# A change to a kernel

A Trainium2 kernel in raw Bass. Each change is traced through the code before it is run; then its result is given, and at the end why.

## The inputs

The reference program's inputs, by name, type and shape:

~~~text
x: float32 [4, 512, 512]
ctx_2048: float32 [4, 1024, 512]
g_xattn: float32 [1]
g_ffn: float32 [1]
L0_xattn_wq: float32 [512, 512]
L0_xattn_bq: float32 [512]
L0_xattn_wkv: float32 [1024, 512]
L0_xattn_bkv: float32 [1024]
L0_xattn_wp: float32 [512, 512]
L0_xattn_bp: float32 [512]
L0_ffn_gate_w: float32 [512, 1536]
L0_ffn_up_w: float32 [512, 1536]
L0_ffn_down_w: float32 [1536, 512]
L0_ffn_gate_scale: float32 [1536]
L0_ffn_up_scale: float32 [1536]
L0_ffn_down_scale: float32 [512]
~~~

## The kernel

This version passes the check below. Parts that the changes do not touch are left out, as marked.

~~~python
from contextlib import ExitStack
import numpy as np
import concourse.bass as bass
from concourse import mybir
ALU = mybir.AluOpType
ACT = mybir.ActivationFunctionType
AX = mybir.AxisListType
F32 = mybir.dt.float32
F16 = mybir.dt.float16
BF16 = mybir.dt.bfloat16
U16 = mybir.dt.uint16
P = 128
B, N, C = 4, 512, 512
M = 1024
H, DH = 16, 32
F = 1536
HG = P // DH
G = H // HG
CT, NT, MT, FT = C // P, N // P, M // P, F // P
# ... lines 20 to 28 left out
EARLY_V = ["V0", "V1", "V2"]
A_SEQ0 = (K_SEQ0 + TURNED + EARLY_V + [f"Q{c}" for c in range(CT)]
          + [f"V{m}" for m in range(len(EARLY_V), MT)])
A_BANK = {n: HEAD_RING[k % 6] for k, n in enumerate(A_SEQ0[:-MT + len(EARLY_V)])}
A_BANK.update({f"V{m}": FREE_RING[m % 4] for m in range(len(EARLY_V), MT)})
# ... lines 34 to 43 left out
D_BANK.update({n: FREE_RING[k % 4] for k, n in enumerate(WIDE)})
D_BANK_LAST = {n: k % 8 for k, n in enumerate(D_SEQ_LAST)}
def quads(g, a=0, b=2 * NT):
    return [("Q", g, i) for i in range(a, b)]
def pairs(g, a=0, b=4 * NT):
    return [("P", g, i) for i in range(a, b)]
PARTS = 2 * NT
DIFFS = [("D", g, i) for g in range(G) for i in range(PARTS)]
def rest(n):
    return [("R",) + DIFFS[n][1:]] + DIFFS[n + 1:n + 2]
STEPS0 = {"V3": [DIFFS[:1], rest(0)], "V4": [rest(1), rest(2)], "V5": [rest(3), rest(4)],
          "V6": [rest(5), rest(6), rest(7)], "V7": [[], [("S", 0, 0)], rest(8)]}
LEAD0 = rest(9)
# ... lines 57 to 63 stand in the diff
K_STEPS = {f"K{n}": [s] for n, s in zip(range(2, 8), quads(0, 0, 6))}
GU_LIST = quads(0, 6, 8) + quads(1, 0, 1) + [("S", 0, 0)] + quads(1, 1) + quads(2, 0, 1)
GU_STEPS = {f"GU{2 * i}": [s] for i, s in enumerate(GU_LIST)}
DOWN_BESIDE = (2, 8)
DOWN_LIST = [("S", 1, 0)] + quads(2, 1)
DOWN_STEPS = {f"DOWN{t}": DOWN_LIST[2 * t:2 * t + 2] for t in range(NT)}
UNIT_STEPS = {u: [s] for u, s in enumerate([("S", 2, 0)] + pairs(3), 1)}
UNIT_STEPS[4 * NT + 3] = [("S", 3, 0)]
UNIT_LISTS = [UNIT_LIST0] + [[s for u in sorted(UNIT_STEPS) for s in UNIT_STEPS[u]]] * (B - 1)
AHEAD_UNITS = ((3, 5, 7, 18, 20) + tuple(range(22, 30)), tuple(range(1, 6)) + tuple(range(8, 25)))
AHEAD = {**K_STEPS, **GU_STEPS, **DOWN_STEPS}
STREAM0 = [s for n in A_SEQ0 for part in STEPS0.get(n, []) for s in part] + LEAD0 + UNIT_LIST0
assert [s for s in STREAM0 if s[0] == "D"] == DIFFS
STREAM0 = [s for s in STREAM0 if s[0] in "RSW"]
STREAM = [s for n in WIDE for s in AHEAD.get(n, [])] + [s for u in range(G * MT) for s in UNIT_STEPS.get(u, [])]
FULLS, FULL_AT, FREE_BEFORE, FREE_AFTER, PREVIOUS = 0, {}, {}, {}, {}
_frees, _before = 0, None
for _b in range(B):
    for _s in (STREAM0 if _b == 0 else STREAM):
        FULLS += _s[0] != "W"
        FULL_AT[_b, _s], FREE_BEFORE[_b, _s], PREVIOUS[_b, _s] = FULLS, _frees, _before
        _frees += {"Q": 2, "P": 1, "R": 1, "S": 0, "W": 0}[_s[0]]
        FREE_AFTER[_b, _s] = _frees
        _before = (_b, _s)
REDUCES = 4 * NT
assert _frees == G * PARTS + (B - 1) * G * REDUCES
UNITS = G * MT
P_SLOTS = 8
ADDED, ADDED_LAST = (0, 2, 4, 6), (0, 1, 2, 3, 4, 5)
POOL_ADDS = (G - 1) * len(ADDED) * HG
# ... lines 94 to 107 stand in the diff
DVE_LOW = 2 * CT
DVE_WQ = DVE_LOW + 14
DVE_WP = DVE_WQ
DVE_SETUP = DVE_WP + 18
def a_count(name):
    return A_SEQ0.index(name) + 1
def a_free_count(name):
    return sum(n[0] not in "SX" for n in A_SEQ0[:A_SEQ0.index(name) + 1])
def hi_count(b, name):
    return b * len(HI_SEQ) + (HI_SEQ0 if b == 0 else HI_SEQ).index(name) + 1
def by_dve(name):
    return name[:2] not in ("OQ", "GU", "SX", "XT")
D_FREES = sum(map(by_dve, D_SEQ))
# ... lines 121 to 124 left out
def d_free_count(b, name):
    seq = d_seq(b)
    return b * D_FREES + sum(map(by_dve, seq[:seq.index(name) + 1]))
# ... lines 128 to 139 left out
def added(b, u):
    g, t = divmod(u, MT)
    return b > 0 and t in (ADDED if g < G - 1 else ADDED_LAST)
def pool_adds(b, u, j):
    g, t = divmod(u, MT)
    return (b - 1) * POOL_ADDS + (g * len(ADDED) + ADDED.index(t)) * HG + j + 1
def dve_adds(b, u, j):
    return (b - 1) * DVE_ADDS + ADDED_LAST.index(u % MT) * HG + j + 1
# ... lines 148 to 153 left out
def pair_count(b, u, j):
    return b * 2 * UNITS + 2 * u + j // 2 + 1
class Steps:
    def __init__(self, eng, sem):
        self.eng, self.sem, self.n = eng, sem, 0
    def mark(self, ins):
        ins.then_inc(self.sem, 1)
        self.n += 1
        return self.n
    def wait(self, n):
        self.eng.wait_ge(self.sem, n)
def build(nc, ctxT, x, wq, wkvT, wp, gate_w, up_w, down_w, bqT, bkT, bv, bp, gsT, usT, ds,
          g_x, g_f, out):
    with ExitStack() as ctx:
        def sb(name, shape, dt=F32):
            return ctx.enter_context(nc.sbuf_tensor(name, shape, dt))
        def sem(name):
            return ctx.enter_context(nc.semaphore(name))
# ... lines 172 to 189 left out
        bq_c = sb("bq_c", [P, CT])
        bk_c = sb("bk_c", [P, CT])
        gs_c = sb("gs_c", [P, FT])
        us_c = sb("us_c", [P, FT])
        g_c = sb("g_c", [P, 2])
        tg_c = sb("tg_c", [P, 2])
        sw_q = sb("sw_q", [P, CT])
        sw_p = sb("sw_p", [P, CT])
        small = sb("small", [P, 64])
        minus = sb("minus", [P, 64], F16)
        sx_in = sb("sx_in", [P, NT])
        table = sb("table", [P, 1])
        cf = sb("cf", [P, CT, CTX_CHUNK])
# ... lines 203 to 212 stand in the diff
        xs = sb("xs", [P, NT, C])
        xq = sb("xq", [P, NT, C], BF16)
        crow = sb("crow", [HG, 2, N], F16)
        mx = sb("mx", [P, 2, NT, 2, HG])
        cm = sb("cm", [P, NT, HG])
        st6 = sb("st6", [P, NT, 6])
        mv = sb("mv", [P, NT, 2])
        rstd = sb("rstd", [P, NT])
        am = sb("am", [P, NT])
        sx = sb("sx", [P, NT])
        rs = sb("rs", [P, NT])
        rden = sb("rden", [P, NT, H])
        diag = cf[:, :, :].rearrange("p c m -> p (c m)")
# ... lines 226 to 245 left out
        down = acc[:, 0:2, :]
        kept = (r1[:, 10:12, :], fus)
        f2 = r1[:, :, :].rearrange("p a n -> p (a n)").bitcast(F16).rearrange(
            "p (s t n) -> p s t n", s=2, t=FT)
        wst = w_up[:, :, :].rearrange("p c f -> p (c f)").bitcast(F32)[:, 0:CT * C].rearrange("p (t c) -> p t c", t=CT)
        wrows = w_down[:, 0:CT, :].bitcast(BF16)
        wdiag = w_down[:, CT:CT + 2, :].rearrange("p a n -> p (a n)").bitcast(F32)
        wkst = vv[:, :, :].rearrange("p (c a) n -> p c (a n)", c=CT)
        cst = r1[:, 0:8, :].rearrange("p (c a) n -> p c (a n)", c=CT)
        gates_in = sem("gates_in")
        biases_in, minus_in, wq_turned = sem("biases_in"), sem("minus_in"), sem("wq_turned")
        consts_in, wq_in, wp_in, wv_in = sem("consts_in"), sem("wq_in"), sem("wp_in"), sem("wv_in")
        wk_in = [sem(f"wk_in{c}") for c in range(CT)]
        c0_in, c0_in_last, ctx0_low = [sem(f"c0_in{c}") for c in range(CT)], sem("c0_in_last"), sem("ctx0_low")
        rows_ready, wv_low, xr_ready, x_copied = (
# ... lines 261 to 267 stand in the diff
        ctx_hi_done, ctx_ready = sem("ctx_hi_done"), sem("ctx_ready")
        xs_in, xn_ready, x_in, x_biased, stored, x_done = (
            sem("xs_in"), sem("xn_ready"), sem("x_in"), sem("x_biased"), sem("stored"), sem("x_done"))
        a_full, a_free, a_hi, qt_ready = sem("a_full"), sem("a_free"), sem("a_hi"), sem("qt_ready")
        dve_step, var_ready, rstd_ready = sem("dve_step"), sem("var_ready"), sem("rstd_ready")
        xq_ready, diag_ready, oy_ready, oq_ready, oqt_copied, x2_ready = (
            sem("xq_ready"), sem("diag_ready"), sem("oy_ready"), sem("oq_ready"), sem("oqt_copied"), sem("x2_ready"))
        stack_in = [sem("stack_in0"), sem("stack_in1")]
        m_full, m_free, cm_ready, crow_ready = sem("m_full"), sem("m_free"), sem("cm_ready"), sem("crow_ready")
        kdiff_ready, diff_full, diff_kept = sem("kdiff_ready"), sem("diff_full"), sem("diff_kept")
        s_full, exp_done, p_used = sem("s_full"), sem("exp_done"), sem("p_used")
        p_pool, p_dve, acc_read = sem("p_pool"), sem("p_dve"), sem("acc_read")
        o_full, o_out, den_out = sem("o_full"), sem("o_out"), sem("den_out")
        d_full, d_free, x2_hi, silu_done, fu_ready, f_hi, f_ready = (
            sem("d_full"), sem("d_free"), sem("x2_hi"), sem("silu_done"), sem("fu_ready"),
            sem("f_hi"), sem("f_ready"))
# ... lines 284 to 286 left out
        w_steps, w_at = [], {}
        def gate_steps(name, src, dst):
            rows = src.rearrange("(c p) f -> p c f", p=P)
            for c in range(CT):
                for k in range(F // WCH):
                    w_at[name, c, k] = len(w_steps)
                    w_steps.append((rows[:, c, k * WCH:(k + 1) * WCH], dst[:, c, k * WCH:(k + 1) * WCH]))
        def down_steps(tiles):
            rows = down_w.rearrange("(c p) f -> p c f", p=P)
            for c in tiles:
                w_at["down", c] = len(w_steps)
                w_steps.append((rows[:, c, :], w_down[:, c, :]))
# ... lines 299 to 302 left out
        assert len(w_steps) == W_STEPS
        block = ctx.enter_context(nc.Block())
        @block.sync
        def _(sp):
            wkv_rows = wkvT.rearrange("(c p) o -> p c o", p=P)
            for c in range(CT):
                sp.dma_start(wkst[:, c, 0:C], wkv_rows[:, c, 0:C]).then_inc(wk_in[c], 16)
            sp.dma_start(xs[:, :, :], x[0].rearrange("(t p) c -> p t c", p=P)).then_inc(xs_in, 16)
            sp.dma_start(cst[:, :, 512:M], ctxT[0].rearrange("(c p) m -> p c m", p=P)[:, :, 512:M]
                         ).then_inc(c0_in_last, 16)
            sp.dma_start(wst, wq.rearrange("(t p) c -> p t c", p=P)).then_inc(wq_in, 16)
            sp.dma_start(wkst[:, :, C:2 * C], wkv_rows[:, :, C:2 * C]).then_inc(wv_in, 16)
            for dst, src in ((gs_c[:, :], gsT), (us_c[:, :], usT),
# ... lines 316 to 321 stand in the diff
            sp.wait_ge(rows_ready, CT)
            sp.dma_start(wst, wp.rearrange("(t p) c -> p t c", p=P)).then_inc(wp_in, 16)
            def stack(dst_of, sources, g):
                for dst4, src in enumerate(sources):
                    for j in range(HG):
                        sp.dma_start(dst_of[dst4 * DH:(dst4 + 1) * DH, g % 2, j, :],
                                     src[j * DH:(j + 1) * DH, g, :]).then_inc(stack_in[g % 2], 16)
            def shift_row(b, g):
                sp.wait_ge(crow_ready, b * G + g + 1)
                sp.dma_start(qst[96:97, g % 2, :, :], crow[0:HG, g % 2, :]).then_inc(stack_in[g % 2], 16)
            def load_x(b):
                sp.dma_start(xs[:, :, :], x[b].rearrange("(t p) c -> p t c", p=P)).then_inc(xs_in, 16)
            def load_residual(b):
                sp.dma_start(xres[:, :, :], x[b].rearrange("(t p) c -> p t c", p=P)).then_inc(x_in, 16)
            for g in range(2):
                sp.wait_ge(a_free, a_free_count(f"K{2 * g + 1}"))
# ... lines 338 to 354 stand in the diff
                    sp.wait_ge(d_free, d_free_count(b, "K1"))
                    stack(kst, (khi, khi, klo), 0)
                    sp.wait_ge(d_free, d_free_count(b, "K3"))
                    stack(kst, (khi, khi, klo), 1)
                    shift_row(b + 1, 0)
                    sp.wait_ge(fu_ready, (b + 1) * FT)
                    stack(qst, (qhi, qlo, qhi), 1)
                    if b + 2 < B:
                        sp.wait_ge(d_full, d_full_count(b, f"GU{2 * FT - 1}"))
                        load_x(b + 2)
                    shift_row(b + 1, 1)
                rows = out[b].rearrange("(t p) c -> p t c", p=P)
                for t in range(NT):
                    sp.wait_ge(x_done, b * NT + t + 1)
                    sp.dma_start(rows[:, t, :], xres[:, t, :]).then_inc(stored, 16)
                if b < B - 1:
                    sp.wait_ge(stored, (b + 1) * NT * 16)
                    load_residual(b + 1)
            sp.wait_ge(stored, B * NT * 16)
        @block.gpsimd
        def _(pool):
# ... lines 376 to 389 left out
            def chunk_buffer(b, c):
                rows = acc[:, 2:4, :].rearrange("p a (c m) -> p a c m", c=CT)
                return (cf, rows[:, 1], rows[:, 0])[c % CHUNK_BUFFERS[b]]
            def load_ctx(b, c):
                pool.dma_start(chunk_buffer(b, c)[:, :, :], ctxT[b].rearrange("(c p) m -> p c m", p=P)[
                    :, :, c * CTX_CHUNK:(c + 1) * CTX_CHUNK]).then_inc(ctx_in[c % 3], 16)
            def split_ctx(b, c):
                n = (b - 1) * CHUNKS + c + 1
                pool.wait_ge(ctx_in[c % 3], ((b - 1) * len(range(c % 3, CHUNKS, 3)) + c // 3 + 1) * 16)
                cf = chunk_buffer(b, c)
                cols = slice(c * CTX_CHUNK, (c + 1) * CTX_CHUNK)
                nc.gpsimd.tensor_tensor(ctx_hi[:, :, cols], cf[:, :, :],
                                        zero[:, 0:1].unsqueeze(2).broadcast_to([P, CT, CTX_CHUNK]),
                                        ALU.add).then_inc(ctx_hi_done, 1)
                pool.wait_ge(ctx_hi_done, n)
                nc.gpsimd.tensor_tensor(ctx_lo[:, :, cols], cf[:, :, :], ctx_hi[:, :, cols],
                                        ALU.subtract).then_inc(ctx_ready, 1)
                pool.wait_ge(ctx_ready, n)
# ... lines 408 to 436 stand in the diff
                                        ALU.subtract).then_inc(wv_low, 1)
            def residual_bias(b):
                pool.wait_ge(x_in, (b + 1) * 16)
                for t in range(NT):
                    nc.gpsimd.tensor_tensor(xres[:, t, :], xres[:, t, :], bp_bc[:, :], ALU.add).then_inc(x_biased, 1)
            def chunk(b, c):
                split_ctx(b, c)
# ... lines 444 to 467 stand in the diff
                        continue
                    g, t = divmod(u, MT)
                    if u == 0:
                        pool.wait_ge(x_done, b * NT)
                    elif t == ADDED[0]:
                        pool.wait_ge(acc_read, (b - 1) * (G - 1) + g)
                    for j in range(HG):
                        i = u * HG + j
                        pool.wait_ge(exp_done, pair_count(b, u, j))
                        if t != ADDED[0]:
                            pool.wait_ge(p_pool, pool_adds(b, u, j) - HG)
                        other = zero[:, 0:1].broadcast_to([P, N]) if t == ADDED[0] else acc[:, j, :]
                        nc.gpsimd.tensor_tensor(acc[:, j, :], prob[:, i % P_SLOTS, :], other,
                                                ALU.add).then_inc(p_pool, 1)
                    if u == ADDED[2] and b < B - 1:
                        inverse_deviation(variance_of_x(b + 1))
                residual_bias(b)
            for b in range(B):
                if b == 0:
                    first_units()
                else:
                    add_units(b)
                inverse_deviation(variance_of_x2(b))
                ahead = b + 2 < B
                if ahead:
                    pool.wait_ge(d_full, d_full_count(b, "K7"))
# ... lines 494 to 501 stand in the diff
                    if ahead and i in CHUNKS_BY_GATES[b]:
                        chunk(b + 2, CHUNKS_BY_GATES[b].index(i))
                for c in range(len(CHUNKS_BY_GATES[b]) if ahead else CHUNKS, CHUNKS):
                    chunk(b + 2, c)
        @block.scalar
        def _(act):
            for c in range(CT):
                act.dma_start(cst[:, c, 0:512], ctxT[0][c * P:(c + 1) * P, 0:512]).then_inc(c0_in[c], 16)
            act.wait_ge(gates_in, 2 * 16)
            nc.scalar.activation(tg_c[:, :], g_c[:, :], ACT.Tanh).then_inc(act_setup, 1)
            for c in range(CT):
                act.wait_ge(wk_in[c], 16)
# ... lines 514 to 530 left out
            def k_half(full, count, bank_no, n):
                ct, half = divmod(n, 2)
                act.wait_ge(full, count)
                nc.scalar.activation(khi[:, ct, half * 512:(half + 1) * 512], bank(bank_no),
                                     ACT.Identity, bias=bk_c[:, ct:ct + 1]).then_inc(a_hi, 1)
            def first_k_halves(names):
                for name in names:
                    k_half(a_full, a_count(name), A_BANK[name], int(name[1:]))
# ... lines 539 to 552 left out
            x_turned(a_full, a_count, lambda name: A_BANK[name])
# ... lines 554 to 575 left out
            act.wait_ge(act_setup, 1)
            nc.scalar.activation(bp_bc[:, :], bp_bc[:, :], ACT.Copy, scale=tg_c[:, 0:1]).then_inc(act_setup, 1)
            nc.scalar.activation(ds_bc[:, :], ds_bc[:, :], ACT.Copy, scale=tg_c[:, 1:2]).then_inc(act_setup, 1)
            def projection_weights(u):
                if u in WP_ROWS:
                    half = WP_ROWS.index(u)
                    integer_rows(DVE_WP, range(2 * half, 2 * half + 2))
                if ("W", 0, 0) in UNIT_ENDS0.get(u, []):
                    act.wait_ge(pe_setup, 2)
                    for half in range(2):
                        nc.scalar.copy(wpT[:, 2 * half:2 * half + 2, :], bank(step_bank(0, ("W", 0, 0)) + half, dt=BF16).rearrange(
                            "p (c n) -> p c n", c=2)).then_inc(act_setup, 1)
                if ("W", 1, 0) in UNIT_ENDS0.get(u, []):
                    act.wait_ge(pe_setup, 3)
                    nc.scalar.activation(swp_bc[:, :], bank(step_bank(0, ("W", 1, 0))), ACT.Copy,
                                         scale=tg_c[:, 0:1]).then_inc(act_setup, 1)
            act.wait_ge(pool_setup, 3)
            for b in range(B):
                nc.scalar.activation(table[:, :], zero[:, :], ACT.Exp)
                for u in range(UNITS):
                    g, t = divmod(u, MT)
                    if u >= 2:
                        act.wait_ge(p_used, b * UNITS + u - 1)
                    for j in range(0, HG, 2):
                        if u >= 2 and added(b, u - 2):
                            if u - 2 < (G - 1) * MT:
# ... lines 602 to 617 left out
                act.wait_ge(p_used, (b + 1) * UNITS)
# ... lines 619 to 621 left out
                if b < B - 1:
# ... lines 623 to 625 left out
                    act.wait_ge(ctx_ready, (b + 1) * CHUNKS)
# ... lines 627 to 658 left out
                        f_split(i - 1)
                f_split(FT - 1)
        @block.vector
        def _(dve):
            step = Steps(dve, dve_step)
            setup = [0]
            def chain(ins, wait=True):
                ins.then_inc(dve_setup, 1)
                setup[0] += 1
                if wait:
                    dve.wait_ge(dve_setup, setup[0])
            def quantise_weight(dst_scale):
                tiles = range(CT)
# ... lines 672 to 686 stand in the diff
                        n = step.mark(nc.vector.tensor_reduce(am[:, t:t + 1], src[:, t, :], AX.X, ALU.max,
                                                              apply_absolute_value=True))
                    yield
                step.wait(n)
                n = step.mark(nc.vector.tensor_scalar(sx[:, :], am[:, :], 1.0 / 127.0, 1e-8, ALU.mult, ALU.max))
                step.wait(n)
                step.wait(step.mark(nc.vector.reciprocal(rs[:, :], sx[:, :])))
            def scaled(src, tiles):
                return [step.mark(nc.vector.tensor_scalar(src[:, t, :], src[:, t, :], rs[:, t:t + 1], 127.0,
                                                          ALU.mult, ALU.min)) for t in tiles]
            def raised(src, tiles, after):
                for t, n in zip(tiles, after):
                    step.wait(n)
                    yield nc.vector.tensor_scalar(src[:, t, :], src[:, t, :], -127.0, ROUND, ALU.max, ALU.add)
            def moments(src, halves=(range(NT),), after=None):
                for part in halves:
# ... lines 703 to 706 left out
                    yield
# ... lines 708 to 712 left out
                nc.vector.tensor_scalar(mv[:, :, 1], mv[:, :, 1], EPS, None, ALU.add).then_inc(var_ready, 1)
            def normalised(dst, src, tiles=range(NT)):
                return [nc.vector.tensor_scalar(dst[:, t, :], src[:, t, :], mv[:, t, 0:1], rstd[:, t:t + 1],
                                                ALU.subtract, ALU.mult) for t in tiles]
# ... lines 717 to 719 left out
            def scale_diagonals():
                for t in range(NT):
                    nc.vector.tensor_scalar(diag[:, t * P:(t + 1) * P], identf[:, :], sx_in[:, t:t + 1], None,
                                            ALU.mult).then_inc(diag_ready, 1)
            def x_ahead(n):
                halves = (range(0, 2), range(2, NT)) if n == 1 else [range(t, t + 1) for t in range(NT)]
                dve.wait_ge(xs_in, (n + 1) * 16)
                yield from moments(xs, halves)
                yield
                dve.wait_ge(rstd_ready, variance_of_x(n))
                for part in halves:
                    for ins in normalised(xs, xs, part):
                        ins.then_inc(xn_ready, 1)
                    yield
                dve.wait_ge(xn_ready, (n + 1) * NT)
                yield from scales(xs, sx_in, halves)
                ends = {}
                for part in halves:
                    ends.update(zip(part, scaled(xs, part)))
                    yield
                for part in (halves if n == 1 else (range(NT),)):
                    for ins in raised(xs, part, [ends[t] for t in part]):
                        ins.then_inc(xr_ready, 1)
                        if n > 1:
                            yield
                    if n == 1:
                        yield
            def k_low(b, n, bank_no, free):
                ct, half = divmod(n, 2)
                cols = slice(half * 512, (half + 1) * 512)
                dve.wait_ge(a_hi, hi_count(b, f"K{n}"))
                nc.vector.scalar_tensor_tensor(out=klo[:, ct, cols], in0=bank(bank_no),
                                               scalar=bk_c[:, ct:ct + 1], in1=khi[:, ct, cols],
                                               op0=ALU.add, op1=ALU.subtract).then_inc(free, 1)
            def q_scaled(n, src):
                nc.vector.scalar_tensor_tensor(
                    out=qt[:, n % 2, :], in0=src, scalar=sw_q[:, n:n + 1], in1=sx_bc,
                    op0=ALU.mult, op1=ALU.mult).then_inc(qt_ready, 1)
            def q_low(b, n, free):
                dve.wait_ge(a_hi, hi_count(b, f"Q{n}"))
                nc.vector.scalar_tensor_tensor(out=qlo[:, n, :], in0=qt[:, n % 2, :], scalar=bq_c[:, n:n + 1],
                                               in1=qhi[:, n, :], op0=ALU.add, op1=ALU.subtract).then_inc(free, 1)
            def key_difference(g):
                dve.wait_ge(a_hi, hi_count(0, f"K{2 * g + 1}"))
                nc.vector.tensor_tensor_reduce(kdiff[:, g % 2, :], khi[:, g, 0:512], khi[:, g, 512:1024], 0.5, -3.0e38,
                                               ALU.subtract, ALU.max, small[:, 9 + g:10 + g]).then_inc(kdiff_ready, 1)
            def maxima(b, steps):
                for s in steps:
# ... lines 768 to 780 left out
                    if kind == "Q":
                        t, half = divmod(i, 2)
# ... lines 783 to 786 left out
                    elif kind == "R":
                        n = g * PARTS + i
                        dve.wait_ge(diff_kept, n + 1)
                        for k in range(2):
                            j = 2 * (i % 2) + k
                            ins = nc.vector.tensor_tensor_reduce(
                                kept[n % 2][:, k, :], bank(PAIR + k), kept[n % 2][:, k, :], 1.0, -3.0e38, ALU.add,
# ... lines 794 to 800 left out
                    if i == {"Q": 2 * NT, "P": 4 * NT, "R": UNITS}[kind] - 1:
# ... lines 802 to 804 left out
            for c in range(CT):
                dve.wait_ge(split_hi, 2 * c + 1)
                chain(nc.vector.tensor_tensor(wkv_lo[:, c, 0:C], wkst[:, c, 0:C], wkv_hi[:, c, 0:C], ALU.subtract), False)
                dve.wait_ge(split_hi, 2 * c + 2)
                chain(nc.vector.tensor_tensor(ctx_lo[:, c, 0:512], cst[:, c, 0:512], ctx_hi[:, c, 0:512],
                                              ALU.subtract), False)
# ... lines 811 to 833 left out
            first_lows(K_SEQ0[7:])
            whole(wq_parts)
            assert setup[0] == DVE_WQ, setup[0]
            def projection_weights():
                dve.wait_ge(wp_in, 16)
                yield from quantise_weight(sw_p)
                for t in range(CT):
                    chain(nc.vector.tensor_scalar(wdiag[:, t * P:(t + 1) * P], identf[:, :], sw_p[:, t:t + 1], None,
                                                  ALU.mult), False)
                assert setup[0] == DVE_SETUP, setup[0]
            w_next = [0]
            def w_magnitudes():
                k = w_next[0]
# ... lines 847 to 861 stand in the diff
            wp_parts = projection_weights()
            dve.wait_ge(consts_in, 5 * 16)
            for n in range(len(EARLY_V)):
                v_tile(a_full, a_count(f"V{n}"), A_BANK[f"V{n}"], a_free, n)
            key_difference(0)
            dve.wait_ge(x_copied, 1)
            for n in range(CT):
                if n >= 2:
                    dve.wait_ge(a_free, a_free_count(f"Q{n - 2}"))
                dve.wait_ge(a_full, a_count(f"Q{n}"))
                q_scaled(n, bank(A_BANK[f"Q{n}"]))
                if n >= 1:
                    q_low(0, n - 1, a_free)
            q_low(0, CT - 1, a_free)
            key_difference(1)
            for n in range(len(EARLY_V), MT):
# ... lines 878 to 883 stand in the diff
                ahead = x_ahead(b + 1) if not last else None
                for u in range(UNITS):
                    g, t = divmod(u, MT)
                    maxima(b, (UNIT_STEPS if b else UNIT_STEPS0).get(u, []))
                    if b == 0 and u in WP_UNITS:
                        next(wp_parts, None)
                    if not last and u in AHEAD_UNITS[b > 0]:
                        next(ahead, None)
                    if b == 0:
                        maxima(0, UNIT_ENDS0.get(u, []))
                    if g == G - 1 and added(b, u):
                        if t == ADDED_LAST[0]:
                            dve.wait_ge(acc_read, b * (G - 1))
                        for j in range(HG):
                            i = u * HG + j
                            dve.wait_ge(exp_done, pair_count(b, u, j))
                            if t == ADDED_LAST[0]:
                                nc.vector.tensor_copy(acc[:, j, :], prob[:, i % P_SLOTS, :]).then_inc(p_dve, 1)
                            else:
                                dve.wait_ge(p_dve, dve_adds(b, u, j) - HG)
                                nc.vector.tensor_tensor(acc[:, j, :], acc[:, j, :], prob[:, i % P_SLOTS, :],
                                                        ALU.add).then_inc(p_dve, 1)
                    for _ in range(W_UNITS[u] if b == 0 else 0):
                        w_magnitudes()
                if not last:
                    assert next(ahead, "end") == "end"
                def next_v(*tiles):
                    for mt in tiles:
                        if not last:
                            v_tile(d_full, d_full_count(b, f"V{mt}"), d_bank(b, f"V{mt}"), d_free, mt)
# ... lines 914 to 921 left out
                for t in range(NT):
                    name = f"O{t}"
                    dve.wait_ge(d_full, d_full_count(b, name))
                    nc.vector.tensor_tensor(onrm[:, t, :].rearrange("p (h d) -> p h d", h=H),
                                            bank(d_bank(b, name)).rearrange("p (h d) -> p h d", h=H),
                                            rden[:, t, :].unsqueeze(2).broadcast_to([P, H, DH]),
                                            ALU.mult).then_inc(d_free, 1)
# ... lines 929 to 936 left out
                for t in range(NT):
# ... lines 938 to 941 left out
                    nc.vector.scalar_tensor_tensor(out=tmp[:, t % 2, :], in0=bank(d_bank(b, name)),
                                                   scalar=sx[:, t:t + 1], in1=swp_bc[:, :],
                                                   op0=ALU.mult, op1=ALU.mult).then_inc(d_free, 1)
                    dve.wait_ge(d_free, d_free_count(b, name))
                    x1_steps.append(step.mark(nc.vector.tensor_tensor(xres[:, t, :], xres[:, t, :], tmp[:, t % 2, :],
                                                                      ALU.add)))
                whole(moments(xres, after=x1_steps))
                next_v(5, 6)
                dve.wait_ge(rstd_ready, variance_of_x2(b))
                for ins in normalised(x2, xres):
                    ins.then_inc(x2_ready, 1)
                next_v(7)
                for c in range(CT):
                    dve.wait_ge(x2_hi, b * CT + c + 1)
                    nc.vector.tensor_tensor(x2T[:, 1, c, :], bank(d_bank(b, f"X2T{c}")), x2T[:, 0, c, :],
                                            ALU.subtract).then_inc(d_free, 1)
# ... lines 958 to 960 left out
                        name = f"Q{n}"
                        dve.wait_ge(d_full, d_full_count(b, name))
                        if n >= 2:
                            dve.wait_ge(d_free, d_free_count(b, f"Q{n - 2}"))
                        q_scaled(n, bank(d_bank(b, name)))
                        if n >= 1:
                            q_low(b + 1, n - 1, d_free)
                    q_low(b + 1, CT - 1, d_free)
                    for n in range(8):
                        maxima(b + 1, AHEAD.get(f"K{n}", []))
                        k_low(b + 1, n, d_bank(b, f"K{n}"), d_free)
                for i in range(FT):
# ... lines 973 to 980 stand in the diff
                        dve.wait_ge(f_ready, b * FT + i - 1)
                    nc.vector.scalar_tensor_tensor(out=fus[:, i % 2, :], in0=bank(d_bank(b, name)),
                                                   scalar=us_c[:, i:i + 1], in1=tmp[:, i % 2, :],
                                                   op0=ALU.mult, op1=ALU.mult).then_inc(fu_ready, 1)
                if b == 0:
                    dve.wait_ge(w_done, W_STEPS)
                for t in range(NT):
                    name = f"DOWN{t}"
                    if not last:
                        maxima(b + 1, AHEAD.get(name, []))
                    dve.wait_ge(d_full, d_full_count(b, name))
                    if t >= 2:
                        dve.wait_ge(x_done, b * NT + t - 1)
                    nc.vector.tensor_tensor(down[:, t % 2, :], bank(d_bank(b, name)), ds_bc[:, :],
                                            ALU.mult).then_inc(d_free, 1)
                    dve.wait_ge(d_free, d_free_count(b, name))
                    nc.vector.tensor_tensor(xres[:, t, :], xres[:, t, :], down[:, t % 2, :], ALU.add).then_inc(x_done, 1)
        @block.tensor
        def _(pe):
            def turn(out, blocks, last=None):
# ... lines 1001 to 1003 left out
                if last is not None:
# ... lines 1005 to 1011 left out
            def pair(out, terms, last, between=()):
# ... lines 1013 to 1020 left out
                assert not between
# ... lines 1022 to 1026 left out
            def k_product(out, n, full, between=()):
                ct, half = divmod(n, 2)
# ... lines 1029 to 1041 left out
            def difference(s):
# ... lines 1043 to 1052 left out
                else:
                    pe.wait_ge(a_free, a_free_count(f"V{MT - 1}"))
# ... lines 1055 to 1060 left out
            def maxima(b, s):
# ... lines 1062 to 1068 left out
                if before is None:
# ... lines 1070 to 1072 left out
                elif before[1][0] == "W":
                    pe.wait_ge(act_setup, 5 + before[1][1])
# ... lines 1075 to 1079 left out
                if kind == "W" and g == 0:
# ... lines 1081 to 1083 left out
                if kind == "W":
# ... lines 1085 to 1104 left out
                elif kind == "Q":
                    t, half = divmod(i, 2)
# ... lines 1107 to 1115 left out
            def scores(b, u, j):
                g, t = divmod(u, MT)
# ... lines 1118 to 1125 left out
                else:
                    pe.wait_ge(a_free, a_free_count(f"V{MT - 1}"))
# ... lines 1128 to 1131 left out
            def values(b, u):
                g, t = divmod(u, MT)
                if u == 0:
                    pe.wait_ge(m_free, FREE_BEFORE[b, next(s for s in UNIT_LISTS[b] if s[0] in "PRS")])
                    if b == 0:
                        pe.wait_ge(diff_kept, sum(step_bank(0, s) == DIFF for s in DIFFS))
# ... lines 1138 to 1140 left out
                for j in range(HG):
                    h = g * HG + j
                    mm = nc.tensor.matmul(ps[j * DH:(j + 1) * DH, O_BANK, :],
                                          vv[:, t, h * DH:(h + 1) * DH], prob[:, (u * HG + j) % P_SLOTS, :],
                                          start=(t == 0), stop=(t == MT - 1))
                if t == MT - 1:
# ... lines 1147 to 1149 left out
            def sums(b, u):
                if added(b, u):
                    return
                g = u // MT
                for j in range(HG):
                    mm = nc.tensor.matmul(ps[j * DH:(j + 1) * DH, DEN_BANK, :], esel[:, g, :],
                                          prob[:, (u * HG + j) % P_SLOTS, :],
                                          start=(u == (0 if b == 0 else 1)), stop=(u == UNITS - 1))
                mm.then_inc(p_used, 1)
            def totals(b, g):
# ... lines 1160 to 1163 left out
                for j in range(HG):
                    mm = nc.tensor.matmul(ps[j * DH:(j + 1) * DH, DEN_BANK, :], esel[:, g, :], acc[:, j, :],
# ... lines 1166 to 1174 left out
            def k_paced(name, high, low):
                ct, half = divmod(int(name[1:]), 2)
# ... lines 1177 to 1186 left out
                mm.then_inc(a_full, 1)
# ... lines 1188 to 1190 left out
            for k, name in enumerate(K_SEQ0):
# ... lines 1192 to 1196 left out
                else:
                    k_product(bank(A_BANK[name]), int(name[1:]), a_full)
            def first_v(n):
                name = f"V{n}"
                a_wait(name)
                v_product(bank(A_BANK[name]), n, a_full, [lambda part=part: [maxima(0, s) for s in part]
# ... lines 1203 to 1205 left out
            scales_product(bank(A_BANK["SX"]), a_full)
            pe.wait_ge(xq_ready, NT)
            for n in range(CT):
                a_wait(f"XT{n}")
                turn_x(A_BANK[f"XT{n}"], n, a_full)
            pe.wait_ge(wv_low, CT)
            for n in range(len(EARLY_V)):
                if n == len(EARLY_V) - 1:
# ... lines 1214 to 1218 left out
            for n in range(CT):
                a_wait(f"Q{n}")
                q_product(bank(A_BANK[f"Q{n}"]), n, a_full)
            for n in range(len(EARLY_V), MT):
# ... lines 1223 to 1227 left out
            for b in range(B):
                last = b == B - 1
                for u in range(UNITS):
                    g, t = divmod(u, MT)
                    beside = list(UNIT_STEPS.get(u, []) if b else UNIT_ENDS0.get(u, []))
# ... lines 1233 to 1249 left out
                values(b, UNITS - 1)
                if b > 0:
                    totals(b, G - 1)
                sums(b, UNITS - 1)
                for name in d_seq(b):
# ... lines 1255 to 1260 left out
                    if before is None:
# ... lines 1262 to 1270 left out
                    if kind == "V":
                        if n == 0:
                            pe.wait_ge(ctx_ready, (b + 1) * CHUNKS)
# ... lines 1274 to 1306 left out
                    elif kind == "GU":
                        i, k = divmod(n, 2)
                        if n == 0:
                            pe.wait_ge(d_free, d_free_count(b, f"X2T{CT - 1}"))
                        if b == 0 and i % (WCH // P) == 0:
                            pe.wait_ge(w_done, w_at[("gate", "up")[k], CT - 1, i // (WCH // P)] + 1)
# ... lines 1313 to 1316 left out
                    else:
                        for i in range(FT):
                            if ahead and i in DOWN_BESIDE:
                                ahead.pop(0)()
                            if n == 0:
                                if b == 0:
                                    pe.wait_ge(w_done, w_at["down", i] + 1)
# ... lines 1324 to 1362 left out
~~~

## The check

Each version is built for the chip and then run in the instruction-level simulator with its race detector on. The run must end, and the outputs must be finite and agree with the reference within bounds. A version can fail by a data race, a semaphore race, a deadlock, NaN or inf, wrong values, a read of memory that it has not written, or a refusal by the build. The simulator fills memory that was never written with NaN and refuses most reads of bytes that still belong to an earlier tile. The race detector takes semaphore waits and drains, with what follows from them, as order. Queue order serves between TensorE's matmuls and transposes, except in the row-tile case below; on another engine it does not order a compute instruction's write after an earlier compute instruction's read, whatever the distance. It also counts as data races, when nothing orders them, two engines on one PSUM bank and 32-partition quadrant, reads included; two matmuls from different row tiles of one tiling mode into one bank and quadrant; and two Pool instructions in which different Q7 cores both read or both write the same 16 partitions, the cores being counted from each operand's start partition. A wait on an engine's compute instruction covers its earlier compute instructions. Most reads of SBUF or PSUM bytes last written under another tensor's name are refused, padding included.

## Change 1, to the kernel above

~~~diff
--- before.py
+++ after.py
@@ -57,7 +57,7 @@
 _first = 10
 UNIT_STEPS0 = {u: rest(_first + u) if _first + u < len(DIFFS) else [] for u in range(G * MT)}
 UNIT_ENDS0 = {PARTS * g - 1 - _first: [("S", g - 1, 0)] for g in range(2, G + 1)}
-UNIT_ENDS0.update({16: [("W", 0, 0)], 18: [("W", 1, 0)]})
+UNIT_ENDS0.update({8: [("W", 0, 0)], 10: [("W", 1, 0)]})
 UNIT_STEPS0[1] = UNIT_STEPS0[1] + [("K", 2, 0)]
 UNIT_STEPS0[7] = UNIT_STEPS0[7] + [("K", 3, 0)]
 UNIT_LIST0 = [s for u in range(G * MT) for s in UNIT_STEPS0[u] + UNIT_ENDS0.get(u, [])]
@@ -94,14 +94,22 @@
 DVE_ADDS = len(ADDED_LAST) * HG
 CTX_CHUNK = 128
 CHUNKS = M // CTX_CHUNK
-CHUNKS_BY_GATES = ((3, 6, 9), (1, 2, 4, 5, 7, 8, 10, 11))
-CHUNK_BUFFERS = (None, 1, 2, 3)
+CHUNKS_BY_GATES = ((1, 2, 4, 5, 7, 8, 10, 11),) * 2
+CHUNK_BUFFERS = (None, 1, 3, 3)
 WCH = 512
 WARM = 40
 W_STEPS = 3 * (C * F // P // WCH)
-W_UNITS = (1,) * 18 + (1, 0, 1, 1, 1) + (1, 1, 1, 1, 1, 1, 1, 1, 0)
-WP_UNITS, WP_ROWS = (9, 10, 11, 13), (12, 14)
-W_VARIANCE, W_GATES = 10, sum(W_UNITS)
+W_EARLY = MT - len(EARLY_V)
+W_UNITS = tuple(int(u not in (11, 2)[:UNITS + W_EARLY - W_STEPS]) for u in range(UNITS))
+WP_UNITS, WP_ROWS = (0, 1, 2, 3, 4, 5, 6), (4, 6)
+W_VARIANCE = 16
+W_ALL = 28
+W_BUFFER = [k % (4 if k < W_ALL else 2) for k in range(W_STEPS)]
+W_BEFORE = [max((i for i in range(k) if W_BUFFER[i] == W_BUFFER[k]), default=None) for k in range(W_STEPS)]
+W_COUNT = [W_BUFFER[:k + 1].count(W_BUFFER[k]) for k in range(W_STEPS)]
+assert W_EARLY + sum(W_UNITS) == W_STEPS
+W_AHEAD = {"shift0": 7, "shift1": 14, "stack2": 16, "keys2": 18, "shift2": 21, "stack3": 23, "keys3": 25, "shift3": 28,
+           "residual": 30}
 DOWN_FREE = 6
 STACK_DMAS = 6 * HG + 1
 X_COPIES = 1 + CT
@@ -203,10 +211,11 @@
         acc = sb("acc", [P, HG, N])
         ctx_hi = sb("ctx_hi", [P, CT, M], F16)
         ctx_lo = sb("ctx_lo", [P, CT, M], F16)
-        w_in = acc[:, 0:2, :]
         kdiff = acc[:, 3, :].bitcast(F16).rearrange("p (s n) -> p s n", s=2)
-        w_mag = acc[:, 2, :].bitcast(BF16).rearrange("p (s n) -> p s n", s=2)
         xres = sb("xres", [P, NT, C])
+        w_in = (acc[:, 0, :], acc[:, 1, :], xres[:, 0, :], xres[:, 1, :])
+        mags = (acc[:, 2, :].bitcast(BF16), xres[:, 2, :].bitcast(BF16))
+        w_mag = [mags[n // 2][:, n % 2 * WCH:(n % 2 + 1) * WCH] for n in range(4)]
         vv = sb("vv", [P, MT, C])
         kst = sb("kst", [P, 2, HG, M], F16)
         qst = sb("qst", [P, 2, HG, N], F16)
@@ -261,7 +270,7 @@
             sem("rows_ready"), sem("wv_low"), sem("xr_ready"), sem("x_copied"))
         pool_setup, dve_setup, act_setup, pe_setup, split_hi, pre_step = (
             sem("pool_setup"), sem("dve_setup"), sem("act_setup"), sem("pe_setup"), sem("split_hi"), sem("pre_step"))
-        w_loaded = [sem("w_loaded0"), sem("w_loaded1")]
+        w_loaded = [sem("w_loaded0"), sem("w_loaded1"), sem("w_loaded2"), sem("w_loaded3")]
         rows_set = sem("rows_set")
         w_mask, w_magnitude, w_done, w_step = sem("w_mask"), sem("w_magnitude"), sem("w_done"), sem("w_step")
         ctx_in = [sem("ctx_in0"), sem("ctx_in1"), sem("ctx_in2")]
@@ -316,6 +325,14 @@
                              (bv_bc[:, :], bv.partition_broadcast(P)), (bp_bc[:, :], bp.partition_broadcast(P)),
                              (ds_bc[:, :], ds.partition_broadcast(P))):
                 sp.dma_start(dst, src).then_inc(consts_in, 16)
+            loads = [0]
+            def load_weights(upto):
+                for k in range(loads[0], upto):
+                    if W_BEFORE[k] is not None:
+                        sp.wait_ge(w_done, W_BEFORE[k] + 1)
+                    sp.dma_start(w_in[W_BUFFER[k]], w_steps[k][0]).then_inc(w_loaded[W_BUFFER[k]], 16)
+                loads[0] = max(loads[0], upto)
+            load_weights(4)
             sp.wait_ge(rows_set, 1)
             sp.dma_start(kst[96:97, :, :, :].rearrange("p s j (a n) -> p (s j a) n", n=64), minus[:, :]
                          ).then_inc(minus_in, 16)
@@ -338,17 +355,29 @@
                 stack(kst, (khi, khi, klo), g)
                 sp.wait_ge(a_free, a_free_count(f"Q{g}"))
                 stack(qst, (qhi, qlo, qhi), g)
-            load_residual(0)
             sp.wait_ge(xq_ready, NT)
             load_x(1)
+            load_weights(W_AHEAD["shift0"])
             shift_row(0, 0)
+            load_weights(W_AHEAD["shift1"])
             shift_row(0, 1)
             for b in range(B):
                 for g in range(2, G):
+                    if b == 0:
+                        load_weights(W_AHEAD[f"stack{g}"])
                     sp.wait_ge(s_full, pair_count(b, (g - 1) * MT - 1, HG - 1))
                     stack(qst, (qhi, qlo, qhi), g)
+                    if b == 0:
+                        load_weights(W_AHEAD[f"keys{g}"])
                     stack(kst, (khi, khi, klo), g)
+                    if b == 0:
+                        load_weights(W_AHEAD[f"shift{g}"])
                     shift_row(b, g)
+                if b == 0:
+                    load_weights(W_AHEAD["residual"])
+                    sp.wait_ge(w_done, W_ALL)
+                    load_residual(0)
+                    load_weights(W_STEPS)
                 if b < B - 1:
                     sp.wait_ge(d_free, d_free_count(b, "Q0"))
                     stack(qst, (qhi, qlo, qhi), 0)
@@ -408,29 +437,21 @@
             def inverse_deviation(n):
                 pool.wait_ge(var_ready, n)
                 nc.gpsimd.tensor_tensor(rstd[:, :], mv[:, :, 1], mhalf[:, :], ALU.pow).then_inc(rstd_ready, 1)
-            def w_load(k):
-                pool.dma_start(w_in[:, k % 2, :], w_steps[k][0]).then_inc(w_loaded[k % 2], 16)
             nc.gpsimd.memset(minus[:, :], -1.0).then_inc(rows_set, 1)
             pool.wait_ge(pool_setup, 7)
             for g in range(G):
                 nc.gpsimd.memset(esel[:, g, g:g + 1], 1.0).then_inc(rows_set, 1)
             def round_weights(k):
+                w, mag = w_in[W_BUFFER[k]], w_mag[W_BUFFER[k]]
                 pool.wait_ge(w_magnitude, k + 1)
-                nc.gpsimd.tensor_tensor(w_in[:, k % 2, :], w_in[:, k % 2, :], w_mag[:, k % 2, :],
-                                        ALU.add).then_inc(w_step, 1)
+                nc.gpsimd.tensor_tensor(w, w, mag, ALU.add).then_inc(w_step, 1)
                 pool.wait_ge(w_step, k + 1)
-                nc.gpsimd.tensor_tensor(w_steps[k][1], w_in[:, k % 2, :], w_mag[:, k % 2, :],
-                                        ALU.subtract).then_inc(w_done, 1)
-                if k + 2 < W_STEPS:
-                    pool.wait_ge(w_done, k + 1)
-                    w_load(k + 2)
+                nc.gpsimd.tensor_tensor(w_steps[k][1], w, mag, ALU.subtract).then_inc(w_done, 1)
             inverse_deviation(1)
             for c in range(CT):
                 pool.wait_ge(split_hi, 2 * CT + c + 1)
                 nc.gpsimd.tensor_tensor(ctx_lo[:, c, 512:M], cst[:, c, 512:M], ctx_hi[:, c, 512:M],
                                         ALU.subtract).then_inc(ctx0_low, 1)
-            w_load(0)
-            w_load(1)
             for c in range(CT):
                 pool.wait_ge(split_hi, 3 * CT + c + 1)
                 nc.gpsimd.tensor_tensor(wkv_lo[:, c, C:2 * C], wkst[:, c, C:2 * C], wkv_hi[:, c, C:2 * C],
@@ -444,24 +465,20 @@
                 if c + CHUNK_BUFFERS[b] < CHUNKS:
                     load_ctx(b, c + CHUNK_BUFFERS[b])
             def first_units():
-                pool.wait_ge(act_setup, 2)
-                pool.wait_ge(a_full, a_count(f"V{MT - 1}"))
-                load_ctx(1, 0)
-                done = 0
                 for k in range(W_STEPS):
+                    if k == W_EARLY:
+                        pool.wait_ge(a_full, a_count(f"V{MT - 1}"))
+                        load_ctx(1, 0)
                     if k == w_at["up", 0, 0]:
                         pool.wait_ge(pe_setup, 3)
-                        residual_bias(0)
-                    if k == W_GATES:
-                        for c in range(done, CHUNKS):
-                            chunk(1, c)
-                        return
                     round_weights(k)
                     if k == W_VARIANCE:
                         inverse_deviation(variance_of_x(1))
-                    if k % 2 and done < CHUNKS:
-                        chunk(1, done)
-                        done += 1
+                    c, odd = divmod(k - W_EARLY, 2)
+                    if odd and 0 <= c < CHUNKS:
+                        chunk(1, c)
+                pool.wait_ge(act_setup, 2)
+                residual_bias(0)
             def add_units(b):
                 for u in range((G - 1) * MT):
                     if not added(b, u):
@@ -494,8 +511,6 @@
                     for c in range(CHUNK_BUFFERS[b + 2]):
                         load_ctx(b + 2, c)
                 for i in range(FT):
-                    if b == 0 and W_GATES + i < W_STEPS:
-                        round_weights(W_GATES + i)
                     pool.wait_ge(f_hi, b * FT + i + 1)
                     nc.gpsimd.tensor_tensor(f2[:, 1, i, :], fus[:, i % 2, :], f2[:, 0, i, :],
                                             ALU.subtract).then_inc(f_ready, 1)
@@ -672,15 +687,15 @@
                 for t in tiles:
                     chain(nc.vector.tensor_reduce(small[:, t:t + 1], wst[:, t, :], AX.X, ALU.max,
                                                   apply_absolute_value=True), t == CT - 1)
-                yield
+                    if t % 2:
+                        yield
                 chain(nc.vector.tensor_scalar(dst_scale[:, :], small[:, 0:CT], 1.0 / 127.0, 1e-8, ALU.mult, ALU.max))
                 chain(nc.vector.reciprocal(small[:, CT:2 * CT], dst_scale[:, :]))
                 for t in tiles:
                     w = wst[:, t, :]
                     chain(nc.vector.tensor_scalar(w, w, small[:, CT + t:CT + t + 1], 127.0, ALU.mult, ALU.min))
                     chain(nc.vector.tensor_scalar(w, w, -127.0, ROUND, ALU.max, ALU.add), False)
-                    if t % 2:
-                        yield
+                    yield
             def scales(src, sx, halves=(range(NT),)):
                 for part in halves:
                     for t in part:
@@ -847,15 +862,14 @@
                 if k == W_STEPS:
                     return
                 w_next[0] += 1
-                dve.wait_ge(w_loaded[k % 2], 16 * (k // 2 + 1))
-                if k >= 2:
-                    dve.wait_ge(w_done, k - 1)
-                nc.vector.tensor_scalar(w_mag[:, k % 2, :].bitcast(U16),
-                                        w_in[:, k % 2, :].bitcast(U16).rearrange("p (n h) -> p n h", h=2)[:, :, 1],
+                w, mag = w_in[W_BUFFER[k]], w_mag[W_BUFFER[k]]
+                dve.wait_ge(w_loaded[W_BUFFER[k]], 16 * W_COUNT[k])
+                if W_BEFORE[k] is not None:
+                    dve.wait_ge(w_done, W_BEFORE[k] + 1)
+                nc.vector.tensor_scalar(mag.bitcast(U16), w.bitcast(U16).rearrange("p (n h) -> p n h", h=2)[:, :, 1],
                                         0x7F80, None, ALU.bitwise_and).then_inc(w_mask, 1)
                 dve.wait_ge(w_mask, k + 1)
-                nc.vector.tensor_scalar(w_mag[:, k % 2, :], w_mag[:, k % 2, :], 2.0 ** -6, 1.5 * 2.0 ** 20,
-                                        ALU.max, ALU.mult).then_inc(w_magnitude, 1)
+                nc.vector.tensor_scalar(mag, mag, 2.0 ** -6, 1.5 * 2.0 ** 20, ALU.max, ALU.mult).then_inc(w_magnitude, 1)
             def v_tile(full, count, bank_no, free, mt):
                 dve.wait_ge(full, count)
                 nc.vector.tensor_tensor(vv[:, mt, :], bank(bank_no), bv_bc[:, :], ALU.add).then_inc(free, 1)
@@ -878,6 +892,7 @@
                 for part in STEPS0.get(f"V{n}", []):
                     maxima(0, part)
                 v_tile(a_full, a_count(f"V{n}"), A_BANK[f"V{n}"], a_free, n)
+                w_magnitudes()
             maxima(0, LEAD0)
             for b in range(B):
                 last = b == B - 1
@@ -973,8 +988,6 @@
                     name = f"GU{2 * i + 1}"
                     if not last:
                         maxima(b + 1, AHEAD.get(f"GU{2 * i}", []))
-                    if b == 0:
-                        w_magnitudes()
                     dve.wait_ge(d_full, d_full_count(b, name))
                     dve.wait_ge(silu_done, b * FT + i + 1)
                     if i >= 2:
~~~

### Trace

1. Hunks in order.
- `UNIT_ENDS0`: the W steps move from units 16, 18 to 8, 10.
- Constants: chunk gates and buffers for batch 2, W schedule, `W_BUFFER`, `W_BEFORE`, `W_COUNT`, `W_AHEAD`, `WP_UNITS`, `WP_ROWS`.
- Buffers: `w_in` becomes acc rows 0, 1 and xres rows 0, 1; `w_mag` becomes four halves in acc row 2 and xres row 2.
- `w_loaded`: four semaphores.
- sync: weight loads move here from Pool, interleaved with stacks and shifts; `load_residual(0)` moves after `w_done` 28.
- Pool: `w_load` is removed; `round_weights` and `first_units` are rewritten; rounds in the gate loop are removed.
- DVE: more yields in `quantise_weight`; `w_magnitudes` is re-indexed, called after V3..V7 and dropped from the gate loop.

2. Constants. W_STEPS = 3·(512·1536/128/512) = 36. W_EARLY = 8−3 = 5. The slice is `(11, 2)[:1]`, so only unit 11 idles: 31+5 = 36 and the assert holds. DVE does k=0..4 after V3..V7, k=5+u for u≤10, and k=4+u for u≥12; u=31 gives k=35.

3. Buffer bookkeeping. For k<28 the buffer is k%4, previous use k−4, count k//4+1. k=28 takes buffer 0, previous 24, count 8; k=29 takes 1, previous 25, count 8; k=30 takes 0, previous 28, count 9. DVE waits `16 * W_COUNT[k]`: 128, 128, 144. Each load waits `w_done` of the previous user, so one DMA at most is outstanding per semaphore. The Trainium skill's DMA page warns about two in-flight DMAs sharing one semaphore; this does not happen here.

4. Can DVE overwrite a magnitude Pool still reads? Magnitude index equals buffer index, and DVE waits `w_done, W_BEFORE[k] + 1` first. Pool's in-place add waits `w_magnitude`, which follows DVE's read of the weights and the landed DMA. The subtract waits `w_step`. All are ordered.

5. Operands. `w.bitcast(U16)` is 1024 wide and gives 512 odd halves; `mag` is 512 BF16. Pool operands stay in SBUF. sync DMAs take 2-D rows into fp32 rows; the weight declarations are not printed, so a cast cannot be excluded on paper, though the bit trick on the loaded words treats them as fp32.

6. Do the first four loads, issued with no wait, strike live bytes? Printed users of acc rows 0 and 1 are `down`, the adds and the matmuls of `totals`, all far later; kdiff is row 3. Printed users of xres are the residual, much later. Lines 226 to 245 could hold further views and are left out.

7. Residual over staging: rows 0, 1, 2 of xres are used by k≤27 only, since k≥28 takes buffers 0, 1 and acc row 2. `sp.wait_ge(w_done, W_ALL)` means 28 rounds finished, and those follow DVE's magnitude writes. `residual_bias(0)` then waits `x_in` 16 and `act_setup` 2 for `bp_bc`. Covered.

8. Does sync deadlock? First trips: up to k=6 waits `w_done` 3, DVE after V5; this precedes shift 0, which is first needed at unit 0. k=4, used after V7, is loaded after `w_done` 1. Up to 14 waits `w_done` 10, k=9, DVE unit 4; shift 1 is needed at unit 8 and S(1) is at unit 5, by which time DVE holds loads through unit 8.
Middle: to 16 waits 12 (unit 6), then scores of unit 7, with DVE supplied through unit 11. To 18 waits 14 (unit 8). To 21 waits 17 (k=16, unit 12); S(2) is at unit 13, shift 2 needed at 16, DVE supplied through 16.
Late: to 23 waits 19 (unit 14), then scores of unit 15, supplied through unit 18. To 25 waits 21 (unit 16). To 28 waits 24 (unit 19); S(3) is at 21, needed at 24, and DVE is supplied through 23. To 30 waits 26 (unit 21); then 28 (unit 23). The last, k=35, waits 34. Every wait points to earlier work.

9. Pool stalls. At `w_at["up", 0, 0]` it waits `pe_setup` 3, now PE unit 10. The w_steps order is left out. Even for up at k=12, loads through k=15 need only `w_done` 12, so DVE passes unit 11 and PE reaches unit 10. No circle.

10. W steps: `WP_UNITS` has seven entries; the generator has 2+4 = 6 yields, and the seventh call writes the diagonals and meets the assert: 4+2+8+4 = 18 chained increments, unchanged. Tiles 0, 1 end at DVE unit 3, read at ACT unit 4; tiles 2, 3 at unit 5, read at 6. The old leads of rows over W steps (14 to 16) persist (6 to 8). Units 8 and 10 do not collide with S keys 5, 13, 21. W has zero frees, and the following R waits `act_setup` 5 or 6. `step_bank` is left out.

11. Removed waits in Pool: `act_setup` 2 and a_full V7 no longer precede rounds 0 to 4. Those touch staging and `w_gate`, for which no printed alias exists. `load_ctx(1, 0)` still follows V7 at k=5, so cf's diagonals and ctx 0 have been consumed. Chunks run at k=6, 8, ..., 20, eight in all.

12. Variance: x_ahead raises `var_ready` at DVE unit 7. Pool answers after k=16, DVE unit 12; DVE needs it at unit 18. No inversion.

13. Batch 2 chunks now use three buffers while b=0. Does the DMA into acc rows 2 and 3 race Pool's last reads of `w_mag`? Pool first waits the second variance of batch 0, whose residual sums use Pool's biased rows; the `x_biased` wait itself lies in left-out lines. Independently, `d_full` for K7 sits late in PE's sequence. Kdiff's readers finish within the units. All eight chunks finish inside b=0, each waiting `ctx_ready`, before `add_units(1)` writes acc. The ctx_in counts are per c%3, and loads c and c+3 are separated by the split.

14. Gate loop: DVE's `w_done, W_STEPS` wait before `down` remains, so acc rows 0 and 1 are free. PE's `w_done` waits are met earlier than before.

15. Weighing. No printed line shows a race, cycle or wrong index. The riskiest new access is the residual DMA into xres over weight staging; `sp.wait_ge(w_done, W_ALL)` closes it. Remaining doubt is in the unseen aliases of acc, xres and `w_gate`, where a race would be met first. The forecast is a pass.

Verdict before the run: it passes the check (chance of passing: 77 in 100).

### Result

The version passed the check. It also gave the right result on a Trainium2 chip.

## Why change 1 passed

A near version deadlocked:

~~~text
DeadlockException: Deadlock detected!
simulate(): machine quiescent with 19 timeline(s) still parked — deadlock:
  core 0 I-1893: parked on SemWait { wait: SyncWait { sync_type: semaphore, id: 179, ant_name: Some("d_full"), wait_mode: sem_ge_imm, wait_value: Some(22), wait_reg: None }, receive_overhead_ns: 8 }
  core 0 I-252: parked on SemWait { wait: SyncWait { sync_type: semaphore, id: 180, ant_name: Some("d_free"), wait_mode: sem_ge_imm, wait_value: Some(22), wait_reg: None }, receive_overhead_ns: 0 }
[cut]
~~~

From that version to this one:

~~~diff
--- before.py
+++ after.py
@@ -100,6 +100,6 @@
 WARM = 40
 W_STEPS = 3 * (C * F // P // WCH)
-W_EARLY = 6
-W_UNITS = tuple(int(u not in (2, 11)) for u in range(UNITS))
+W_EARLY = MT - len(EARLY_V)
+W_UNITS = tuple(int(u not in (11, 2)[:UNITS + W_EARLY - W_STEPS]) for u in range(UNITS))
 WP_UNITS, WP_ROWS = (0, 1, 2, 3, 4, 5, 6), (4, 6)
 W_VARIANCE = 16
~~~

The riskiest point is a count kept on two engines. Pool's `first_units` runs `for k in range(W_STEPS)`, 36 rounds, and round k waits `w_magnitude, k + 1`. DVE alone raises `w_magnitude`: once after each tile in `for n in range(len(EARLY_V), MT)`, 5 calls, then `W_UNITS[u]` times per unit of batch 0.

With `W_EARLY = MT - len(EARLY_V)`, the 5 follows that loop's length. The slice `(11, 2)[:UNITS + W_EARLY - W_STEPS]` is `(11, 2)[:1]`, so only unit 11 idles: 5 + 31 = 36.

The near version said `W_EARLY = 6` and idled units 2 and 11. The sum 6 + 30 = 36 satisfied the assert, but the V loop still made 5 calls, so DVE raised 35. Pool's round k = 35 waits for 36 for ever, and `residual_bias(0)`, placed after the loop, never runs.

The message is cut: it shows two of the 19 parked timelines, waits on `d_full` 22 and `d_free` 22. These are likely downstream, through lines left out; the part shown names no `w_magnitude` wait. The rule, that a wait on a semaphore raised by 1 at a time, as `w_magnitude` is, needs as many increments as its value, comes from the code.

The trace in hindsight. The forecast was right. Step 2 decided it: it put k=0..4 on V3..V7 and reached k=35 at unit 31, which is 36 magnitudes for 36 rounds. The last step named the residual DMA as the riskiest access instead; the near run points to the count. Steps 6, 9, 11 and 13 leaned on left-out lines: aliases of acc and xres, the step order, the consumers of cf, and the readers of kdiff and the bias wait. The pass settles these for the simulator's check, and the right result on the chip is a separate observation.

To carry over. When work is moved between loops on two engines, count the producer's calls from its own loop bounds and compare them with the consumer's last wait; an assert on a constant such as `W_EARLY` does not check the loop it stands for.
